# A change to a kernel

A Trainium2 kernel in raw Bass. Each change is traced through the code before it is run; then its result is given, and at the end why.

## The inputs

From the reference program:

~~~python
kernel_name = 'mk_cond_seq_d4_seqx_r4_b946c6'
~~~

The reference program's inputs, by name, type and shape:

~~~text
x: float32 [4, 512, 256]
cond_1024: float32 [4, 256]
L0_cond_norm1_w: float32 [256]
L0_cond_film1_w: float32 [256, 512]
L0_cond_film1_b: float32 [512]
L0_cond_q_w: float32 [256, 256]
L0_cond_q_b: float32 [256]
L0_cond_k_w: float32 [256, 256]
L0_cond_k_b: float32 [256]
L0_cond_v_w: float32 [256, 256]
L0_cond_v_b: float32 [256]
L0_cond_proj_w: float32 [256, 256]
L0_cond_proj_b: float32 [256]
L0_cond_norm2_w: float32 [256]
L0_cond_film2_w: float32 [256, 512]
L0_cond_film2_b: float32 [512]
L0_cond_mlp_w1: float32 [256, 1024]
L0_cond_mlp_b1: float32 [1024]
L0_cond_mlp_w2: float32 [1024, 256]
L0_cond_mlp_b2: float32 [256]
L1_cond_mat_qkv_w: float32 [768, 256]
L1_cond_q_bias: float32 [256]
L1_cond_v_bias: float32 [256]
L1_cond_scale_mul: float32 [1, 16, 1, 1]
L1_cond_proj_w: float32 [256, 256]
L1_cond_proj_b: float32 [256]
L1_cond_ada_w: float32 [1536, 256]
L1_cond_ada_b: float32 [1536]
L1_cond_fc1_w: float32 [1024, 256]
L1_cond_fc1_b: float32 [1024]
L1_cond_fc2_w: float32 [256, 1024]
L1_cond_fc2_b: float32 [256]
L2_cond_Wqkv: float32 [256, 768]
L2_cond_bqkv: float32 [768]
L2_cond_Wproj: float32 [256, 256]
L2_cond_bproj: float32 [256]
L2_cond_W1: float32 [256, 1024]
L2_cond_b1: float32 [1024]
L2_cond_W2: float32 [1024, 256]
L2_cond_b2: float32 [256]
L2_cond_Wt: float32 [256, 1536]
L2_cond_bt: float32 [1536]
L2_cond_g1: float32 [256]
L2_cond_be1: float32 [256]
L2_cond_g2: float32 [256]
L2_cond_be2: float32 [256]
L3_cond_ln_g: float32 [256]
L3_cond_ln_b: float32 [256]
L3_cond_Wg: float32 [256, 256]
L3_cond_bg: float32 [256]
L3_cond_Wb: float32 [256, 256]
L3_cond_bb: float32 [256]
L3_cond_Wqkv: float32 [768, 256]
L3_cond_bqkv: float32 [768]
L3_cond_Wp: float32 [256, 256]
L3_cond_bp: float32 [256]
L3_cond_W1: float32 [1024, 256]
L3_cond_b1: float32 [1024]
L3_cond_W2: float32 [256, 1024]
L3_cond_b2: float32 [256]
~~~

## The kernel

This version passes the check below. Parts that the changes do not touch are left out, as marked.

~~~python
from contextlib import ExitStack
import concourse.bass as bass
from concourse import mybir
F32 = mybir.dt.float32
F32R = mybir.dt.float32r
ALU = mybir.AluOpType
ACT = mybir.ActivationFunctionType
AX_X = mybir.AxisListType.X
LAYERS, BATCH, TOK, DIM, HID = 4, 4, 512, 256, 1024
HEADS, HD = 16, 16
P = 128
CH = DIM // P
TT = TOK // P
MT = HID // P
UNITS = HEADS // 4
JOBS = LAYERS * BATCH
TICKS = UNITS * TT
RING = 3
BLK = 64
KS = 3 * HD
EPS = (1e-6, 1e-6, 1e-5, 1e-5)
SCALE = (DIM ** -0.5, 1.0, HD ** -0.5, 1.0)
C_Q, C_K, C_V, C_B1, C_MB, C_G, C_BE, N_COL = 0, 2, 4, 6, 14, 22, 26, 30
R_PB, R_FB, R_GB, R_QK, R_SM, R_LG, R_LB = 0, 1024, 1792, 3328, 3840, 3856, 4112
N_ROW = 4368
def layer(j):
    return j // BATCH
def batch(j):
    return j % BATCH
def multi(j):
    return layer(j) > 0
def plan_steps():
    plan = []
    def add(kind, a, i=0):
        plan.append((kind, a, i))
    def prep(j):
        at = {t: [] for t in range(TICKS)}
        if j >= JOBS:
            return at
        at[0] += [("stat1", j, 0)]
        at[1] += [("norm1", j, 0)]
        at[2] += [("hT1", j, c) for c in range(CH)]
        at[4] += [("v", j, i) for i in range(2)]
        if layer(j) == 1:
            at[4] += [("qktok", j, t) for t in range(TT)]
            at[5] += [("qkss", j, t) for t in range(TT)]
            at[6] += [("qknorm", j, t) for t in range(TT)]
            at[7] += [(x, j, i) for i in range(2) for x in "qk"] + [("stack", UNITS * j, 0)]
            at[8] += [("stack", UNITS * j + 1, 0)]
        else:
            at[4] += [(x, j, i) for i in range(2) for x in "qk"]
            if multi(j):
                at[5] += [("stack", UNITS * j, 0)]
                at[8] += [("stack", UNITS * j + 1, 0)]
        if multi(j):
            at[12] += [("stack", UNITS * j + 2, 0)]
        return at
    def post(j):
        at = {t: [] for t in range(TICKS)}
        if j < 0:
            return at
        if multi(j):
            at[2] += [("oT1", j, c) for c in range(TT)]
            at[3] += [("oT2", j, c) for c in range(CH)]
        at[5] += [("proj", j, i) for i in range(2)]
        at[6] += [("stat2", j, 0)]
        at[7] += [("norm2", j, 0)]
        if layer(j) < LAYERS - 1:
            at[8] += [("hT2", j, c) for c in range(CH)]
            at[9] += [("fc1", j, m) for m in range(MT)]
            at[11] += [("fc2", j, 0)]
            at[12] += [("fc2", j, 1)]
        else:
            at[8] += [("final", j, t) for t in range(TT)]
        return at
    def max_tick(u, c):
        if u < UNITS * JOBS:
            for n in range(4):
                add("max", u, 4 * c + n)
            if c == TT - 1:
                add("shift", u)
    add("load_mod", 0)
    add("load_qkv", 0)
    add("load_post", 0)
    add("mod", 0)
    add("load_mod", 1)
    first = prep(0)
    for t in range(TICKS):
        for s in first[t]:
            plan.append(s)
    for w in range(JOBS + 1):
        before, after = post(w - 1), prep(w + 1)
        for t in range(TICKS):
            if w < JOBS:
                g, c = divmod(t, TT)
                if multi(w):
                    if t == 0:
                        add("stack", UNITS * w + 3)
                    add("scores", UNITS * w + g, c)
                elif t < TT:
                    add("scores0", w, t)
                u = UNITS * w + g + 2
                if u >= UNITS * BATCH:
                    max_tick(u, c)
            if w < JOBS and not multi(w):
                if 2 <= t < 2 + TT:
                    add("pT0", w, t - 2)
                if t in (7, 8):
                    add("av0", w, t - 7)
            if t > 0 and w < JOBS and multi(w):
                add("av", UNITS * w + (t - 1) // TT, (t - 1) % TT)
            if t == 0 and w > BATCH:
                add("av", UNITS * w - 1, TT - 1)
            if t == 3 and w in (BATCH - 1, BATCH):
                add("vones", w + 1)
            for s in before[t] + after[t]:
                plan.append(s)
            if w < JOBS:
                if t == 13 and multi(w):
                    add("gate", w)
                if t == 14 and batch(w) == 2 and layer(w) < LAYERS - 1:
                    add("mod", layer(w) + 1)
                if t == 11 and batch(w) == 2 and layer(w) < LAYERS - 1:
                    add("load_qkv", layer(w) + 1)
                if t == 13 and batch(w) == 0 and multi(w) :
                    add("load_post", layer(w))
                if t == 15 and batch(w) == 2 and layer(w) < LAYERS - 2:
                    add("load_mod", layer(w) + 2)
                if t == 15 and batch(w) == 3 and layer(w) < LAYERS - 1:
                    add("load_gate", layer(w) + 1)
    return plan
PLAN = plan_steps()
RINGED = ("hT1", "v", "qktok", "q", "k", "max", "shift", "oT1", "oT2", "proj", "hT2", "fc1",
          "fc2", "gate", "mod", "pT0", "av0")
NTH, USE, USES = {}, {}, []
_count = {}
for _s in PLAN:
    _count[_s[0]] = _count.get(_s[0], 0) + 1
    NTH[_s] = _count[_s[0]]
    if _s[0] in RINGED:
        USE[_s] = len(USES)
        USES.append(_s)
def nth(kind, a, i=0):
    return NTH[(kind, a, i)]
def use(kind, a, i=0):
    return USE[(kind, a, i)] + 1
def cond_blocks_kernel(nc, x, cond, cols, rows, wqkv, wp, w1, w2, wmod, wgate, out):
    x_v = x.rearrange("b (t p) d -> p b t d", p=P)
    out_v = out.rearrange("b (t p) d -> p b t d", p=P)
    with ExitStack() as ctx:
        def sb(name, shape, dt=F32):
            return ctx.enter_context(nc.sbuf_tensor(name, shape, dt))
        def sem(name):
            return ctx.enter_context(nc.semaphore(name))
        X = sb("X", [P, BATCH * TT, DIM])
# ... lines 156 to 163 left out
        wqkv_s = sb("wqkv_s", [P, CH, 3 * DIM])
# ... lines 165 to 177 left out
        qk = sb("qk", [P, 4, TOK])
# ... lines 179 to 183 left out
        SQ = [sb(f"SQ{i}", [P, 2, TOK], F32R) for i in range(4)]
        SK = [sb(f"SK{i}", [P, 2, TOK], F32R) for i in range(4)]
        VW = HEADS * (HD + 1)
        V = [sb(f"V{i}", [P, TT, VW + 16]) for i in range(2)]
        probs = sb("probs", [P, 4, 2 * TOK])
# ... lines 189 to 205 left out
        ST = [ctx.enter_context(nc.psum_tensor(f"ST{i}", [P, 2 * TOK], F32)) for i in range(2)]
        AVB = ctx.enter_context(nc.psum_tensor("AVB", [P, TOK], F32))
        ring = [ctx.enter_context(nc.psum_tensor(f"ring{i}", [P, TOK], F32)) for i in range(RING)]
        def bank(kind, a, i=0):
            return ring[USE[(kind, a, i)] % RING]
        kinds = sorted({s[0] for s in PLAN if not s[0].startswith("load") and s[0] != "stack"})
        done = {k: sem("done_" + k) for k in kinds}
        pe_ring = sem("pe_ring")
        pe_scores = sem("pe_scores")
        pe_av = sem("pe_av")
# ... lines 216 to 230 left out
        in_qkv, in_post, in_mod, in_gate = sem("in_qkv"), sem("in_post"), sem("in_mod"), sem("in_gate")
        out_sem = sem("out_sem")
        dve_seq, act_seq, pool_seq = sem("dve_seq"), sem("act_seq"), sem("pool_seq")
        const_ready = sem("const_ready")
        cond_ready = sem("cond_ready")
        e_ready = sem("e_ready")
        def post_loads(l):
            return 3 if l < LAYERS - 1 else 1
        POST_IN = [16 * sum(post_loads(i) for i in range(l + 1)) for l in range(LAYERS)]
        def STACK_IN(u):
            return 16 * 12 * ((u - UNITS * BATCH) // 4 + 1)
        def SHIFT_IN(u):
            return 16 * 2 * ((u - UNITS * BATCH) // 2 + 1)
        def slot_free(eng, u):
            if u - 4 >= UNITS * BATCH:
                eng.wait_ge(pe_scores, 2 * nth("scores", u - 4, TT - 1))
        def unit_job(u):
            return u // UNITS
        def wcond(l):
            return condS if l in (1, 2) else condT
        block = ctx.enter_context(nc.Block())
        @block.sync
        def _(sp):
            sp.dma_start(colv[:, :, :], cols).then_inc(small_in, 16)
            sp.dma_start(condT[:, :, :], cond.rearrange("(c p) b -> p c b", p=P)).then_inc(small_in, 16)
            sp.dma_start(rowv[:, :], rows.partition_broadcast(P)).then_inc(small_in, 16)
            for b in range(BATCH):
                sp.dma_start(X[:, b * TT:(b + 1) * TT, :], x_v[:, b]).then_inc(x_in[b], 16)
            for kind, a, i in PLAN:
                if kind == "load_qkv":
                    if a > 0:
                        j = (a - 1) * BATCH + 3
                        sp.wait_ge(pe_ring, use("qktok", j, 3) if a == 2 else use("k", j, 1))
                    sp.dma_start(wqkv_s[:, :, :], wqkv[a].rearrange("(c p) n -> p c n", p=P)).then_inc(in_qkv, 16)
                elif kind == "load_post":
                    if a > 0:
                        sp.wait_ge(pe_ring, use("fc2", a * BATCH - 1, 1))
                    sp.dma_start(wp_s[:, :, :], wp[a].rearrange("(c p) n -> p c n", p=P)).then_inc(in_post, 16)
                    if a < LAYERS - 1:
                        sp.dma_start(w1_s[:, :, :], w1[a].rearrange("(c p) n -> p c n", p=P)).then_inc(in_post, 16)
                        sp.dma_start(w2_s[:, :, :], w2[a].rearrange("(m p) n -> p m n", p=P)).then_inc(in_post, 16)
                elif kind == "load_mod":
                    if a > 0:
                        sp.wait_ge(pe_ring, use("mod", a - 1))
                    sp.dma_start(wmod_s[:, :, :], wmod[a].rearrange("(c p) n -> p c n", p=P)).then_inc(in_mod, 16)
                elif kind == "load_gate":
                    if a > 1:
                        sp.wait_ge(pe_ring, use("gate", a * BATCH - 1))
                    sp.dma_start(wgate_s[:, :, :], wgate[a - 1].rearrange("(c p) n -> p c n", p=P)).then_inc(in_gate, 16)
                elif kind == "stack":
                    j, g = divmod(a, UNITS)
                    sp.wait_ge(done["k"], nth("k", j, 1))
                    sp.wait_ge(done["q"], nth("q", j, 1))
                    slot_free(sp, a)
                    sp.wait_ge(const_ready, 1)
                    for stack, parts in ((SQ[a % 4], (qh, ql, qh)), (SK[a % 4], (kh, kh, kl))):
                        for r, part in enumerate(parts):
                            for par in range(2):
                                src = part[2 * HD * g + HD * par:2 * HD * g + HD * par + HD, :, :]
                                dst = stack[BLK * par + HD * r:BLK * par + HD * r + HD, :, :]
                                sp.dma_start(dst.bitcast(F32), src.bitcast(F32)).then_inc(stacked[a % 4], 16)
                elif kind == "shift":
                    sp.wait_ge(done["shift"], nth("shift", a))
                    for par in range(2):
                        d = SQ[a % 4][BLK * par + KS:BLK * par + KS + 1, :, :]
                        dst = bass.AP(d.tensor, d.offset, [[2 * TOK, 1], [P, 8], [1, P]]).bitcast(F32)
                        s = cT[8 * par:8 * par + 8, a % 2, :]
                        src = bass.AP(s.tensor, s.offset, [[2 * P, 8], [P, 1], [1, P]]).bitcast(F32)
                        sp.dma_start(dst, s.bitcast(F32)).then_inc(shifted[a % 2], 16)
                elif kind == "final":
                    sp.wait_ge(done["final"], nth("final", a, i))
                    sp.dma_start(out_v[:, batch(a), i], tok2[:, i, :]).then_inc(out_sem, 16)
            sp.wait_ge(out_sem, 16 * BATCH * TT)
        @block.tensor
        def _(pe):
            def claim(kind, a, i):
                n = USE[(kind, a, i)]
                if n >= RING:
                    k, b, m = USES[n - RING]
                    pe.wait_ge(done[k], nth(k, b, m))
                return ring[n % RING]
            pe.wait_ge(const_ready, 1)
            pe.wait_ge(small_in, 48)
            for kind, a, i in PLAN:
                o = claim(kind, a, i) if kind in RINGED else None
                mm = None
                if kind == "mod":
                    pe.wait_ge(in_mod, 16 * (a + 1))
                    pe.wait_ge(cond_ready, 1)
                    for m in range(8 if a < LAYERS - 1 else 4):
                        for c in range(CH):
                            mm = pe.matmul(o[:, BATCH * m:BATCH * m + BATCH], wmod_s[:, c, m * P:(m + 1) * P],
                                           wcond(a)[:, c, :], start=(c == 0), stop=(c == CH - 1))
                elif kind == "gate":
                    pe.wait_ge(in_gate, 16 * layer(a))
                    for c in range(CH):
                        mm = pe.matmul(o[:, :], wcond(layer(a))[:, c, batch(a):batch(a) + 1].to_broadcast([P, P]),
                                       wgate_s[:, c, :], start=(c == 0), stop=(c == CH - 1))
                elif kind in ("hT1", "hT2"):
                    src = tok1 if kind == "hT1" else tok2
                    norm = "norm1" if kind == "hT1" else "norm2"
                    pe.wait_ge(done[norm], nth(norm, a))
                    for t in range(TT):
                        mm = pe.transpose(o[:, t * P:(t + 1) * P], src[:, t, i * P:(i + 1) * P], ident[:, :])
                elif kind == "v":
                    pe.wait_ge(done["hT1"], nth("hT1", a, CH - 1))
                    pe.wait_ge(in_qkv, 16 * (layer(a) + 1))
                    for t in range(2):
                        for c in range(CH):
                            tok = (2 * i + t) * P
                            mm = pe.matmul(o[:, t * DIM:(t + 1) * DIM], hT[:, c, tok:tok + P],
                                           wqkv_s[:, c, 2 * DIM:3 * DIM], start=(c == 0), stop=(c == CH - 1))
                elif kind == "qktok":
                    for c in range(CH):
                        mm = pe.matmul(o[:, :], hT[:, c, i * P:(i + 1) * P], wqkv_s[:, c, 0:2 * DIM],
                                       start=(c == 0), stop=(c == CH - 1))
                elif kind in ("q", "k"):
                    off = DIM * (kind == "k") + i * P
                    if layer(a) == 1:
                        pe.wait_ge(done["qknorm"], nth("qknorm", a, TT - 1))
                        for t in range(TT):
                            mm = pe.transpose(o[:, t * P:(t + 1) * P], qk[:, t, off:off + P], ident[:, :])
                    else:
                        for c in range(CH):
                            mm = pe.matmul(o[:, :], wqkv_s[:, c, off:off + P], hT[:, c, :],
                                           start=(c == 0), stop=(c == CH - 1))
                elif kind == "max":
                    if i == 0:
                        pe.wait_ge(stacked[a % 4], STACK_IN(a))
                    n, c = i % 4, i // 4
                    r = BLK * (n % 2)
                    mm = pe.matmul(o[:, :], SQ[a % 4][r:r + KS, n // 2, c * P:(c + 1) * P],
                                   SK[a % 4][r:r + KS, n // 2, :], start=True, stop=True)
                elif kind == "shift":
                    pe.wait_ge(done["max"], nth("max", a, 15))
                    mm = pe.transpose(o[0:16, 0:P], m16[:, a % 2, :], ident[:, :])
                elif kind == "scores":
                    t = nth("scores", a, i) - 1
                    if i == 0:
                        pe.wait_ge(shifted[a % 2], SHIFT_IN(a))
                    for h in range(2):
                        if t >= 1:
                            pe.wait_ge(done["scores"], 2 * (t - 1) + h + 1)
                        else:
                            pe.wait_ge(done["scores0"], nth("scores0", BATCH - 1, TT - 1))
                        for par in range(2):
                            r = BLK * par
                            mm = pe.matmul(ST[h][:, par * TOK:(par + 1) * TOK],
                                           SK[a % 4][r:r + KS + 1, h, i * P:(i + 1) * P],
                                           SQ[a % 4][r:r + KS + 1, h, :], start=True, stop=True)
                        mm.then_inc(pe_scores, 1)
                    continue
                elif kind == "av":
                    j, g = divmod(a, UNITS)
                    t = nth("av", a, i) - 1
                    if i == 0:
                        pe.wait_ge(done["v"], nth("v", j, 1))
                        if t > 0:
                            pe.wait_ge(unit_out, t // TT)
                    for n in range(4):
                        if n % 2 == 0:
                            pe.wait_ge(done["scores"], 2 * t + n // 2 + 1)
                        h = 4 * g + n
                        mm = pe.matmul(AVB[32 * n:32 * n + 32, :], V[j % 2][:, i, (HD + 1) * h:(HD + 1) * h + 32],
                                       probs[:, (2 * t + n // 2) % 4, (n % 2) * TOK:(n % 2 + 1) * TOK],
                                       start=(i == 0), stop=(i == TT - 1))
                    mm.then_inc(pe_av, 1)
                    continue
                elif kind == "scores0":
# ... lines 400 to 405 left out
                    for c in range(CH):
                        mm = pe.matmul(ST[t % 2][:, 0:TOK], qk[:, c, i * P:(i + 1) * P], qk[:, 2 + c, :],
                                       start=(c == 0), stop=(c == CH - 1))
                    mm.then_inc(pe_s0, 1)
                    continue
                elif kind == "pT0":
                    pe.wait_ge(done["scores0"], nth("scores0", a, i))
                    for t in range(TT):
                        mm = pe.transpose(o[:, t * P:(t + 1) * P], probs[:, i, t * P:(t + 1) * P], ident[:, :])
                elif kind == "av0":
                    pe.wait_ge(done["pT0"], nth("pT0", a, TT - 1))
                    pe.wait_ge(done["v"], nth("v", a, 1))
                    for t in range(TT):
# ... lines 419 to 424 left out
                elif kind == "oT2":
                    pe.wait_ge(done["oT1"], nth("oT1", a, TT - 1))
                    for t in range(TT):
                        mm = pe.transpose(o[:, t * P:(t + 1) * P], tok2[:, t, i * P:(i + 1) * P], ident[:, :])
                elif kind == "proj":
                    if multi(a):
                        pe.wait_ge(done["oT2"], nth("oT2", a, CH - 1))
                    else:
                        pe.wait_ge(done["av0"], nth("av0", a, 1))
                    pe.wait_ge(in_post, POST_IN[layer(a)])
                    for t in range(2):
# ... lines 436 to 445 left out
                elif kind == "fc2":
                    pe.wait_ge(done["fc1"], nth("fc1", a, MT - 1))
                    for t in range(2):
                        tok = (2 * i + t) * P
# ... lines 450 to 452 left out
                if mm is not None:
                    mm.then_inc(pe_ring, 1)
        @block.scalar
        def _(act):
            act.wait_ge(small_in, 48)
            act.activation(condE[:, :, :], condT[:, :, :], ACT.Exp, scale=-1.0).then_inc(e_ready, 1)
            act.wait_ge(cond_ready, 1)
            act.activation(smrow[:, :], smrow[:, :], ACT.Exp).then_inc(e_ready, 1)
            for kind, a, i in PLAN:
                if kind in ("hT1", "hT2"):
                    l, b, second = layer(a), batch(a), kind == "hT2"
                    act.wait_ge(pe_ring, use(kind, a, i))
                    act.wait_ge(done["mod"], nth("mod", l))
                    n = 2 * second + i
                    if not second and a > 0 and i == 0:
                        act.wait_ge(pe_ring, use("qktok", a - 1, TT - 1) if layer(a - 1) == 1 else use("k", a - 1, 1))
                    if second and i == 0:
                        act.wait_ge(pe_ring, use("proj", a, 1))
                        if a > 0:
                            act.wait_ge(pe_ring, use("fc1", a - 1, MT - 1))
                    dst = postT if second else hT
                    act.activation(dst[:, i, :], bank(kind, a, i)[:, :], ACT.Identity,
                                   bias=modb[:, l % 2, n, b:b + 1], scale=mods[:, l % 2, n, b:b + 1]
                                   ).then_inc(done[kind], 1)
                elif kind == "v":
                    act.wait_ge(pe_ring, use(kind, a, i))
                    if i == 0 and a >= 2:
                        if multi(a - 2):
                            act.wait_ge(pe_av, nth("av", UNITS * (a - 1) - 1, TT - 1))
                        else:
                            act.wait_ge(pe_ring, use("av0", a - 2, 1))
                    src = bank(kind, a, i)
                    if multi(a):
                        if layer(a) == 1 and batch(a) < 2 and i == 0:
                            act.wait_ge(done["vones"], batch(a) + 1)
                        for t in range(2):
                            dst = V[a % 2][:, 2 * i + t, 0:VW].rearrange("p (h e) -> p h e", e=HD + 1)[:, :, 0:HD]
# ... lines 490 to 495 left out
                elif kind == "qktok":
                    t = nth(kind, a, i) - 1
                    act.wait_ge(done["qktok"], t + 1)
                    if t >= 1:
                        act.wait_ge(ss_ready, t)
                    act.activation(sq[:, :], qk[:, i, :], ACT.Square).then_inc(sq_ready, 1)
                elif kind in ("q", "k"):
                    l = layer(a)
                    act.wait_ge(pe_ring, use(kind, a, i))
                    col = (C_Q if kind == "q" else C_K) + i
                    if l == 0:
                        if a > 0:
                            act.wait_ge(pe_s0, nth("scores0", a - 1, TT - 1))
                        act.activation(qk[:, 2 * (kind == "k") + i, :], bank(kind, a, i)[:, :], ACT.Identity,
                                       bias=colv[:, l, col:col + 1]).then_inc(done[kind], 1)
                    else:
                        if a > BATCH:
                            for g in range(UNITS):
                                act.wait_ge(stacked[g], STACK_IN(UNITS * (a - 1) + g))
                        hi = qh if kind == "q" else kh
                        if l == 1:
                            act.activation(hi[:, i, :], bank(kind, a, i)[:, :], ACT.Copy).then_inc(hi_ready, 1)
                        else:
                            act.activation(hi[:, i, :], bank(kind, a, i)[:, :], ACT.Identity,
                                           bias=colv[:, l, col:col + 1]).then_inc(hi_ready, 1)
                elif kind == "scores":
                    t = nth("scores", a, i) - 1
                    for h in range(2):
                        act.wait_ge(pe_scores, 2 * t + h + 1)
                        if t >= 2:
                            act.wait_ge(pe_av, t - 1)
                        elif t == 0 and h == 0:
                            act.wait_ge(pe_ring, use("pT0", BATCH - 1, TT - 1))
                        act.activation(probs[:, (2 * t + h) % 4, :], ST[h][:, :], ACT.Exp,
                                       scale=SCALE[layer(unit_job(a))]).then_inc(done["scores"], 1)
                elif kind == "scores0":
                    t = nth("scores0", a, i) - 1
                    act.wait_ge(nb_ready, t + 1)
                    if t >= TT:
                        act.wait_ge(pe_ring, use("pT0", a - 1, i))
                    act.activation(probs[:, i, 0:TOK], ST[t % 2][:, 0:TOK], ACT.Exp, bias=nb0[:, i:i + 1],
                                   scale=SCALE[0], accum_out=sum0[:, i:i + 1]).then_inc(exp0, 1)
                elif kind == "pT0":
                    act.wait_ge(pe_ring, use(kind, a, i))
                    if a > 1:
                        act.wait_ge(pe_ring, use("fc2", a - 2, 1))
                    if a > 0:
                        act.wait_ge(pe_ring, use("av0", a - 1, 1))
                    act.activation(gT[:, 0:TT, i * P:(i + 1) * P],
                                   bank(kind, a, i)[:, :].rearrange("p (k q) -> p k q", k=TT),
# ... lines 546 to 552 left out
                elif kind == "av" and i == TT - 1:
                    act.wait_ge(pe_av, nth("av", a, i))
                    j, g = divmod(a, UNITS)
                    if g == 0 and j > BATCH:
                        act.wait_ge(pe_ring, use("oT1", j - 1, TT - 1))
                    if g == 2 and j == BATCH:
                        act.wait_ge(pe_ring, use("proj", j - 1, 1))
                    act.activation(oU[:, g, :], AVB[:, :], ACT.Copy).then_inc(unit_out, 1)
                elif kind == "oT2":
                    l = layer(a)
                    act.wait_ge(pe_ring, use(kind, a, i))
                    if i == 0 and layer(a - 1) < LAYERS - 1:
                        act.wait_ge(pe_ring, use("fc1", a - 1, MT - 1))
                    elif i == 0:
                        act.wait_ge(pe_ring, use("proj", a - 1, 1))
                    act.activation(postT[:, i, :], bank(kind, a, i)[:, :], ACT.Identity,
                                   bias=colv[:, l, C_V + i:C_V + i + 1],
                                   scale=(1.0 if l < LAYERS - 1 else DIM ** -0.5)).then_inc(done[kind], 1)
                elif kind == "fc1":
                    act.wait_ge(pe_ring, use(kind, a, i))
                    if i == 0:
                        if a > 0:
                            act.wait_ge(pe_ring, use("fc2", a - 1, 1))
                        if a + 1 < BATCH:
                            act.wait_ge(pe_ring, use("av0", a + 1, 1))
                    act.activation(gT[:, i, :], bank(kind, a, i)[:, :], ACT.Gelu,
                                   bias=colv[:, layer(a), C_B1 + i:C_B1 + i + 1]).then_inc(done[kind], 1)
        @block.vector
        def _(dve):
            n_seq = [0]
            def link(ins):
                n_seq[0] += 1
                ins.then_inc(dve_seq, 1)
                dve.wait_ge(dve_seq, n_seq[0])
# ... lines 587 to 596 left out
            for kind, a, i in PLAN:
                if kind == "mod":
# ... lines 599 to 606 left out
                    for s in range(n // 4):
# ... lines 608 to 614 left out
                        ins = nc.vector.tensor_tensor(modb[:, q, 2 * s:2 * s + 2, :], sc, sh, ALU.add)
                    ins.then_inc(done["mod"], 1)
                elif kind == "vones":
                    dve.wait_ge(pe_ring, use("av0", a - 2, 1))
                    nc.vector.memset(V[a % 2][:, :, :], 1.0).then_inc(done[kind], 1)
                elif kind == "gate":
                    l, b = layer(a), batch(a)
                    dve.wait_ge(pe_ring, use(kind, a))
                    if l >= 2:
                        dve.wait_ge(done["fc2"], nth("fc2", a - BATCH, 1))
                    nc.vector.tensor_tensor(gates[:, b, :], bank(kind, a)[:, :],
                                            rowv[:, R_GB + 512 * (l - 1):R_GB + 512 * l], ALU.add
                                            ).then_inc(done["gate"], 1)
                elif kind in ("stat1", "stat2"):
                    w = int(kind == "stat2")
# ... lines 630 to 634 left out
                    else:
                        dve.wait_ge(done["fc2"], nth("fc2", a - BATCH, 1))
                    for t in range(TT):
                        ins = nc.vector.bn_stats(stats[:, w, t, :], X[:, TT * b + t, :])
# ... lines 639 to 646 left out
                elif kind in ("norm1", "norm2"):
# ... lines 648 to 651 left out
                    if w:
                        if multi(a):
                            dve.wait_ge(pe_ring, use("oT2", a, CH - 1))
                        if a > 0 and not multi(a):
                            dve.wait_ge(pe_ring, use("hT2", a - 1, CH - 1))
                    elif a > 0:
                        dve.wait_ge(pe_ring, use("hT1", a - 1, CH - 1))
                    for t in range(TT):
                        if l == 0:
# ... lines 661 to 666 left out
                elif kind == "qktok":
                    dve.wait_ge(pe_ring, use(kind, a, i))
                    if a == BATCH:
                        dve.wait_ge(pe_s0, nth("scores0", BATCH - 1, TT - 1))
                    else:
                        dve.wait_ge(pe_ring, use("k", a - 1, 1))
# ... lines 673 to 676 left out
                    if a > BATCH and i == 0:
                        dve.wait_ge(done["qkss"], nth("qkss", a - 1, TT - 1))
                    nc.vector.tensor_reduce(ss[:, i, :], sq[:, :].rearrange("p (h d) -> p h d", d=HD),
                                            AX_X, ALU.add).then_inc(ss_ready, 1)
                elif kind == "qknorm":
                    dve.wait_ge(done["qkss"], nth("qkss", a, i))
                    r = rs[:, i, :].unsqueeze(2).to_broadcast([P, 2 * HEADS, HD])
                    v = qk[:, i, :].rearrange("p (h d) -> p h d", d=HD)
# ... lines 685 to 699 left out
                elif kind == "max":
# ... lines 701 to 703 left out
                    if i == 0 and a - 2 >= UNITS * BATCH:
                        dve.wait_ge(pe_ring, use("shift", a - 2))
                    nc.vector.tensor_reduce(m16[:, a % 2, col:col + 1], bank(kind, a, i)[:, :], AX_X, ALU.max,
                                            negate=True).then_inc(done["max"], 1)
                elif kind == "shift":
                    dve.wait_ge(pe_ring, use(kind, a))
                    if a - 2 >= UNITS * BATCH:
                        dve.wait_ge(shifted[a % 2], SHIFT_IN(a - 2))
                    nc.vector.tensor_copy(cT[:, a % 2, :], bank(kind, a)[0:16, 0:P]).then_inc(done["shift"], 1)
                elif kind == "scores0":
                    t = nth(kind, a, i) - 1
# ... lines 715 to 722 left out
                    nc.vector.tensor_scalar(probs[:, i, 0:TOK], probs[:, i, 0:TOK], rc0[:, i:i + 1], None,
                                            ALU.mult).then_inc(done["scores0"], 1)
                elif kind == "oT1":
                    dve.wait_ge(pe_ring, use(kind, a, i))
# ... lines 727 to 735 left out
                elif kind in ("proj", "fc2"):
# ... lines 737 to 740 left out
                    elif a > 0 and layer(a - 1) < LAYERS - 1:
                        dve.wait_ge(done["fc2"], nth("fc2", a - 1, i))
                    elif a > 0:
                        dve.wait_ge(done["proj"], nth("proj", a - 1, i))
# ... lines 745 to 749 left out
        def _(pool):
            n_seq = [0]
            def link(ins):
                n_seq[0] += 1
                ins.then_inc(pool_seq, 1)
                pool.wait_ge(pool_seq, n_seq[0])
# ... lines 756 to 759 left out
            for kind, a, i in PLAN:
# ... lines 761 to 769 left out
                elif kind == "qkss":
                    pool.wait_ge(ss_ready, nth(kind, a, i))
                    pool.wait_ge(e_ready, 2)
                    if a > BATCH:
                        pool.wait_ge(done["qknorm"], nth("qknorm", a - 1, i))
                    link(nc.gpsimd.tensor_scalar(ss[:, i, :], ss[:, i, :], 1e-24, None, ALU.max))
                    link(nc.gpsimd.tensor_tensor(rs[:, i, :], ss[:, i, :], mhalf[:, :], ALU.pow))
                    nc.gpsimd.tensor_tensor(rs[:, i, 0:HEADS], rs[:, i, 0:HEADS], smrow[:, :], ALU.mult
                                            ).then_inc(done[kind], 1)
                elif kind in ("proj", "fc2"):
                    l, b = layer(a), batch(a)
                    pool.wait_ge(y1 if kind == "proj" else y2, nth(kind, a, i))
                    if l in (1, 2):
                        pool.wait_ge(done["gate"], nth("gate", a))
                        off = 0 if kind == "proj" else DIM
                        g = gates[:, b, off:off + DIM].unsqueeze(1).to_broadcast([P, 2, DIM])
# ... lines 786 to 792 left out
                    if l == LAYERS - 1 and i == 0:
                        pool.wait_ge(done["gate"], nth("gate", a))
                        gm, bt = gates[:, b, 0:DIM], gates[:, b, DIM:2 * DIM]
                        if True:
# ... lines 797 to 807 left out
def kernel(**inputs):
# ... lines 809 to 813 left out
    def regroup(w):
        return w.reshape(HEADS, HD, 3, -1).transpose(2, 0, 1, 3).reshape(3 * DIM, -1)
    def parts(w, order):
        return np.concatenate([w[..., DIM * n:DIM * (n + 1)] for n in order], axis=-1)
    def by_unit(w, blocks):
        out = [w[..., DIM * n:DIM * (n + 1)] for n in range(w.shape[-1] // DIM)]
        for n in range(blocks):
            v = out[n].reshape(-1, UNITS, 2, 2, HD).transpose(0, 2, 1, 3, 4)
            out[n] = v.reshape(w.shape[:-1] + (DIM,))
        return np.concatenate(out, axis=-1)
# ... lines 824 to 858 left out
    for name, a in host.items():
        a = np.ascontiguousarray(a)
        arrays[f"in_{name}"] = a
        args.append(nc.dram_tensor(f"in_{name}", a.shape, mybir.dt.from_np(a.dtype), kind="ExternalInput").ap())
    out = nc.dram_tensor("out", (BATCH, TOK, DIM), F32, kind="ExternalOutput").ap()
# ... lines 864 to 867 left out
~~~

## The check

Each version is built for the chip and then run in the instruction-level simulator with its race detector on. The run must end, and the outputs must be finite and agree with the reference within bounds. A version can fail by a data race, a semaphore race, a deadlock, NaN or inf, wrong values, a read of memory that it has not written, or a refusal by the build. The simulator fills memory that was never written with NaN and refuses most reads of bytes that still belong to an earlier tile.

## Change 1, to the kernel above

~~~diff
--- before.py
+++ after.py
@@ -40,19 +40,17 @@
         at[0] += [("stat1", j, 0)]
         at[1] += [("norm1", j, 0)]
         at[2] += [("hT1", j, c) for c in range(CH)]
-        at[4] += [("v", j, i) for i in range(2)]
         if layer(j) == 1:
-            at[4] += [("qktok", j, t) for t in range(TT)]
-            at[5] += [("qkss", j, t) for t in range(TT)]
-            at[6] += [("qknorm", j, t) for t in range(TT)]
-            at[7] += [(x, j, i) for i in range(2) for x in "qk"] + [("stack", UNITS * j, 0)]
+            at[3] += [("qktok", j, t) for t in range(TT)] + [("qkss", j, t) for t in range(TT)]
+            at[4] += [("qknorm", j, t) for t in range(TT)]
+            at[5] += [(x, j, i) for i in range(2) for x in "qk"]
+        else:
+            at[3] += [("q", j, 0), ("k", j, 0)]
+            at[4] += [("q", j, 1), ("k", j, 1)]
+        at[6] += [("v", j, i) for i in range(2)]
+        if multi(j):
+            at[5] += [("stack", UNITS * j, 0)]
             at[8] += [("stack", UNITS * j + 1, 0)]
-        else:
-            at[4] += [(x, j, i) for i in range(2) for x in "qk"]
-            if multi(j):
-                at[5] += [("stack", UNITS * j, 0)]
-                at[8] += [("stack", UNITS * j + 1, 0)]
-        if multi(j):
             at[12] += [("stack", UNITS * j + 2, 0)]
         return at
     def post(j):
@@ -60,25 +58,30 @@
         if j < 0:
             return at
         if multi(j):
-            at[2] += [("oT1", j, c) for c in range(TT)]
-            at[3] += [("oT2", j, c) for c in range(CH)]
+            at[1] += [("oT1", j, c) for c in range(TT)]
+            at[2] += [("oT2", j, c) for c in range(CH)]
         at[5] += [("proj", j, i) for i in range(2)]
         at[6] += [("stat2", j, 0)]
         at[7] += [("norm2", j, 0)]
         if layer(j) < LAYERS - 1:
             at[8] += [("hT2", j, c) for c in range(CH)]
-            at[9] += [("fc1", j, m) for m in range(MT)]
-            at[11] += [("fc2", j, 0)]
-            at[12] += [("fc2", j, 1)]
+            at[9] += [("fc1", j, m) for m in range(MT // 2)]
+            at[10] += [("fc1", j, m) for m in range(MT // 2, MT)]
+            at[12] += [("fc2", j, 0)]
+            at[13] += [("fc2", j, 1)]
         else:
             at[8] += [("final", j, t) for t in range(TT)]
         return at
-    def max_tick(u, c):
-        if u < UNITS * JOBS:
-            for n in range(4):
-                add("max", u, 4 * c + n)
-            if c == TT - 1:
-                add("shift", u)
+    def weave(attention, maxima, rest):
+        if not attention or not maxima:
+            plan.extend(attention + maxima + rest)
+            return
+        cut = len(rest) // 2
+        scores, av = attention[:2], attention[2:]
+        parts = [scores[:1], maxima[:1], scores[1:], maxima[1:2], rest[:cut], maxima[2:3], av,
+                 rest[cut:], maxima[3:]]
+        for part in parts:
+            plan.extend(part)
     add("load_mod", 0)
     add("load_qkv", 0)
     add("load_post", 0)
@@ -86,47 +89,50 @@
     add("load_mod", 1)
     first = prep(0)
     for t in range(TICKS):
-        for s in first[t]:
-            plan.append(s)
+        plan.extend(first[t])
     for w in range(JOBS + 1):
         before, after = post(w - 1), prep(w + 1)
         for t in range(TICKS):
+            rest = before[t] + after[t]
+            attention, maxima = [], []
+            g, c = divmod(t, TT)
+            if w < JOBS and multi(w):
+                if t == 0:
+                    add("stack", UNITS * w + 3)
+                attention += [("scores", UNITS * w + g, 2 * c + h) for h in range(2)]
+            if t > 0 and w < JOBS and multi(w):
+                attention += [("av", UNITS * w + (t - 1) // TT, (t - 1) % TT)]
+            if t == 0 and w > BATCH:
+                attention += [("av", UNITS * w - 1, TT - 1)]
+            u = UNITS * w + g + 2
+            if UNITS * BATCH <= u < UNITS * JOBS:
+                maxima = [("max", u, 4 * c + n) for n in range(4)]
+                if c == TT - 1:
+                    maxima += [("shift", u, 0)]
+            if w < BATCH:
+                if t < TT:
+                    rest = [("scores0", w, t)] + rest
+                if 2 <= t < 2 + TT:
+                    rest = [("pT0", w, t - 2)] + rest
+                if t in (7, 8):
+                    rest = [("av0", w, t - 7)] + rest
+            if t == 3 and w in (BATCH - 1, BATCH):
+                rest = [("vones", w + 1, 0)] + rest
             if w < JOBS:
-                g, c = divmod(t, TT)
-                if multi(w):
-                    if t == 0:
-                        add("stack", UNITS * w + 3)
-                    add("scores", UNITS * w + g, c)
-                elif t < TT:
-                    add("scores0", w, t)
-                u = UNITS * w + g + 2
-                if u >= UNITS * BATCH:
-                    max_tick(u, c)
-            if w < JOBS and not multi(w):
-                if 2 <= t < 2 + TT:
-                    add("pT0", w, t - 2)
-                if t in (7, 8):
-                    add("av0", w, t - 7)
-            if t > 0 and w < JOBS and multi(w):
-                add("av", UNITS * w + (t - 1) // TT, (t - 1) % TT)
-            if t == 0 and w > BATCH:
-                add("av", UNITS * w - 1, TT - 1)
-            if t == 3 and w in (BATCH - 1, BATCH):
-                add("vones", w + 1)
-            for s in before[t] + after[t]:
-                plan.append(s)
+                last = layer(w) == LAYERS - 1
+                if t == 11 and multi(w):
+                    rest += [("gate", w, 0)]
+                if t == 14 and batch(w) == 2 and not last:
+                    rest += [("mod", layer(w) + 1, 0)]
+            weave(attention, maxima, rest)
             if w < JOBS:
-                if t == 13 and multi(w):
-                    add("gate", w)
-                if t == 14 and batch(w) == 2 and layer(w) < LAYERS - 1:
-                    add("mod", layer(w) + 1)
-                if t == 11 and batch(w) == 2 and layer(w) < LAYERS - 1:
+                if t == 7 and batch(w) == 2 and not last:
                     add("load_qkv", layer(w) + 1)
-                if t == 13 and batch(w) == 0 and multi(w) :
+                if t == 14 and batch(w) == 0 and multi(w):
                     add("load_post", layer(w))
                 if t == 15 and batch(w) == 2 and layer(w) < LAYERS - 2:
                     add("load_mod", layer(w) + 2)
-                if t == 15 and batch(w) == 3 and layer(w) < LAYERS - 1:
+                if t == 15 and batch(w) == 3 and not last:
                     add("load_gate", layer(w) + 1)
     return plan
 PLAN = plan_steps()
@@ -243,7 +249,7 @@
             return 16 * 2 * ((u - UNITS * BATCH) // 2 + 1)
         def slot_free(eng, u):
             if u - 4 >= UNITS * BATCH:
-                eng.wait_ge(pe_scores, 2 * nth("scores", u - 4, TT - 1))
+                eng.wait_ge(pe_scores, nth("scores", u - 4, 2 * TT - 1))
         def unit_job(u):
             return u // UNITS
         def wcond(l):
@@ -260,7 +266,7 @@
                 if kind == "load_qkv":
                     if a > 0:
                         j = (a - 1) * BATCH + 3
-                        sp.wait_ge(pe_ring, use("qktok", j, 3) if a == 2 else use("k", j, 1))
+                        sp.wait_ge(pe_ring, use("v", j, 1))
                     sp.dma_start(wqkv_s[:, :, :], wqkv[a].rearrange("(c p) n -> p c n", p=P)).then_inc(in_qkv, 16)
                 elif kind == "load_post":
                     if a > 0:
@@ -314,6 +320,9 @@
             for kind, a, i in PLAN:
                 o = claim(kind, a, i) if kind in RINGED else None
                 mm = None
+                if kind in ("q", "k", "qktok", "v"):
+                    pe.wait_ge(done["hT1"], nth("hT1", a, CH - 1))
+                    pe.wait_ge(in_qkv, 16 * (layer(a) + 1))
                 if kind == "mod":
                     pe.wait_ge(in_mod, 16 * (a + 1))
                     pe.wait_ge(cond_ready, 1)
@@ -333,8 +342,6 @@
                     for t in range(TT):
                         mm = pe.transpose(o[:, t * P:(t + 1) * P], src[:, t, i * P:(i + 1) * P], ident[:, :])
                 elif kind == "v":
-                    pe.wait_ge(done["hT1"], nth("hT1", a, CH - 1))
-                    pe.wait_ge(in_qkv, 16 * (layer(a) + 1))
                     for t in range(2):
                         for c in range(CH):
                             tok = (2 * i + t) * P
@@ -365,20 +372,19 @@
                     pe.wait_ge(done["max"], nth("max", a, 15))
                     mm = pe.transpose(o[0:16, 0:P], m16[:, a % 2, :], ident[:, :])
                 elif kind == "scores":
-                    t = nth("scores", a, i) - 1
+                    n, c, h = nth("scores", a, i) - 1, i // 2, i % 2
                     if i == 0:
                         pe.wait_ge(shifted[a % 2], SHIFT_IN(a))
-                    for h in range(2):
-                        if t >= 1:
-                            pe.wait_ge(done["scores"], 2 * (t - 1) + h + 1)
-                        else:
-                            pe.wait_ge(done["scores0"], nth("scores0", BATCH - 1, TT - 1))
-                        for par in range(2):
-                            r = BLK * par
-                            mm = pe.matmul(ST[h][:, par * TOK:(par + 1) * TOK],
-                                           SK[a % 4][r:r + KS + 1, h, i * P:(i + 1) * P],
-                                           SQ[a % 4][r:r + KS + 1, h, :], start=True, stop=True)
-                        mm.then_inc(pe_scores, 1)
+                    if n >= 2:
+                        pe.wait_ge(done["scores"], n - 1)
+                    else:
+                        pe.wait_ge(done["scores0"], nth("scores0", BATCH - 1, TT - 1))
+                    for par in range(2):
+                        r = BLK * par
+                        mm = pe.matmul(ST[h][:, par * TOK:(par + 1) * TOK],
+                                       SK[a % 4][r:r + KS + 1, h, c * P:(c + 1) * P],
+                                       SQ[a % 4][r:r + KS + 1, h, :], start=True, stop=True)
+                    mm.then_inc(pe_scores, 1)
                     continue
                 elif kind == "av":
                     j, g = divmod(a, UNITS)
@@ -465,7 +471,7 @@
                     act.wait_ge(done["mod"], nth("mod", l))
                     n = 2 * second + i
                     if not second and a > 0 and i == 0:
-                        act.wait_ge(pe_ring, use("qktok", a - 1, TT - 1) if layer(a - 1) == 1 else use("k", a - 1, 1))
+                        act.wait_ge(pe_ring, use("v", a - 1, 1))
                     if second and i == 0:
                         act.wait_ge(pe_ring, use("proj", a, 1))
                         if a > 0:
@@ -519,15 +525,14 @@
                             act.activation(hi[:, i, :], bank(kind, a, i)[:, :], ACT.Identity,
                                            bias=colv[:, l, col:col + 1]).then_inc(hi_ready, 1)
                 elif kind == "scores":
-                    t = nth("scores", a, i) - 1
-                    for h in range(2):
-                        act.wait_ge(pe_scores, 2 * t + h + 1)
-                        if t >= 2:
-                            act.wait_ge(pe_av, t - 1)
-                        elif t == 0 and h == 0:
-                            act.wait_ge(pe_ring, use("pT0", BATCH - 1, TT - 1))
-                        act.activation(probs[:, (2 * t + h) % 4, :], ST[h][:, :], ACT.Exp,
-                                       scale=SCALE[layer(unit_job(a))]).then_inc(done["scores"], 1)
+                    n = nth("scores", a, i) - 1
+                    act.wait_ge(pe_scores, n + 1)
+                    if n >= 4:
+                        act.wait_ge(pe_av, n // 2 - 1)
+                    elif n == 0:
+                        act.wait_ge(pe_ring, use("pT0", BATCH - 1, TT - 1))
+                    act.activation(probs[:, n % 4, :], ST[n % 2][:, :], ACT.Exp,
+                                   scale=SCALE[layer(unit_job(a))]).then_inc(done["scores"], 1)
                 elif kind == "scores0":
                     t = nth("scores0", a, i) - 1
                     act.wait_ge(nb_ready, t + 1)
~~~

### Trace

1. The diff, in order.
 - `prep`: q/k/qktok/qkss/qknorm move earlier and v moves to tick 6. This touches hT, wqkv_s, qk, ss/rs and V.
 - `post`: oT1 and oT2 move to ticks 1 and 2, fc1 is split over 9 and 10, and fc2 moves to 12 and 13.
 - `weave` replaces `max_tick`.
 - Main loop: scores becomes 8 entries per unit, gate moves to t=11, load_qkv to t=7 and load_post to t=14.
 - `slot_free` uses `nth("scores", u - 4, 2 * TT - 1)`.
 - load_qkv and the hT overwrite wait on `use("v", ..., 1)`.
 - PE waits for hT1 and in_qkv before q, k, qktok and v.
 - PE and ACT scores are re-indexed (ST, probs, pe_scores, pe_av).

2. Plan completeness. `attention` holds two scores with i=2c+h, so i runs 0..7, then at most one av. At w=4, t=0 it holds only two scores. At w=16, t=0 it is `[av(63,3)]` with empty maxima (u=66 is above 63), and `weave` extends plainly. With both lists present, the parts give scores0, max0, scores1, max1, half of rest, max2, av, the other half, then max3 and shift. Nothing is lost or duplicated. For w=3, g=2, u=16 is the first max unit; w=15, g=1 gives u=63, the last. Keys such as `("gate", w, 0)` match `use(kind, a)`.

3. PE scores and ST. n is 0-based; job 4, unit 16 starts at n=0. n=0 and n=1 wait for the last scores0. n=2 waits done["scores"]>=1, which is the Exp of n=0, the last reader of ST[0]. n=9 waits 8, the Exp of n=7 from ST[1]. Eight entries per unit keep h=i%2 equal to n%2. The last, n=383, waits 382, whose final increment is entry 381. ST reuse closes.

4. probs. ACT n writes slot n%4. At n=4 it waits pe_av>=1, and av index 0 read slots 0 and 1. At n=5 the same value covers slot 1. At n=10 it waits 4, so av 3 (slots 6%4=2 and 3) is finished. n=0 waits for pT0(3,3), and the in-order ACT queue carries that to 1..3. PE av index t waits done["scores"]>=2t+1 and 2t+2, which still matches one increment per half. av of chunk T-2 sits at tick T-1, before the scores of chunk T, so there is no cycle.

5. slot_free: nth(scores,u-4,7) counts single entries, and pe_scores rises once per entry. Unit 20 waits for 8, all of unit 16. max(u-4) precedes those scores on PE, where the Trainium skill (TensorE page) says matmuls start and complete in program order. stack(4j), at tick 5 of window j-1, needs scores from ticks 0..3; 4j+1 at 8 needs 4..7; 4j+2 at 12 needs 8..11; 4j+3 at the next t=0 needs 12..15. All come earlier.

6. Are stacks ready for max? max(4j) starts at t=8 (stack at 5), 4j+1 at t=12 (stack at 8), 4j+2 at t=0 of window j (stack at 12 before), and 4j+3 at t=4 (stack at 0). The shift of u follows its 16 maxima and precedes scores(u) by more than a unit. shift(u+2) depends on PE maxima after scores(u,0), so the shared `shifted[a % 2]` cannot be raised early past that wait. Semaphore use closes.

7. hT. Is v now the last reader? In every layer qktok or q/k precede v in the plan, and layer 1's q/k transposes read qk. `act.wait_ge(pe_ring, use("v", a - 1, 1))` therefore covers all readers. The removed v waits are now in the common prelude, so q at tick 3 waits for done["hT1"] and in_qkv itself. The first q/qktok no longer depends on v having run before it.

8. wqkv_s. load_qkv(l+1) at w batch 2, t=7 waits for v(w+1,1), placed at tick 6 of that window. For l+1=2, w=6 and j=7: v(7,1) is the last layer-1 reader. In the first layer, w=2 and j=3 likewise. The q/k of job 8 (w=7, tick 3) wait 48. Closes.

9. qk tile. Layer 0 q(a,0) at tick 3 waits pe_s0 for scores0(a-1,3). In the tick the list becomes `pT0(w,1), scores0(w,3), q, k`, so scores0 comes first. For job 4, vones, pT0, scores0(3,3) then qktok; the DVE waits pe_s0 at a==BATCH. Later qktok waits for k(a-1,1). No inversion.

10. A wait to check: ACT qktok t waits ss_ready>=t, which DVE raises in its own qktok(t-1), earlier in the plan. Can the weave make a cycle? At w=5, t=3, rest is 4 qktok + 4 qkss, cut=4, so max2 and av lie between. PE max2 claims qktok1's bank, released by DVE's done["qktok"]. av waits on Exp of tick 2, earlier on ACT. DVE's reduces, which raise ss_ready, come in its qktok steps, before max2 and av. At w=4 vones makes 9 entries, cut=4: vones, qktok0..2, max2, av, qktok3. max2 claims qktok0 and qktok3 claims qktok1, both released by DVE. ACT, at qktok1, has already done both scores of the tick; it waits there for DVE's add in qktok1 and reduce in qktok0, and that reduce needs from ACT only the Square in qktok0. Inside qktok, Square(t) follows ss_ready t. At w=3, pT0(3,1) and scores0(3,3) are ahead of qktok on all engines. No deadlock.

11. The split. ACT q/k wait `STACK_IN(UNITS * (a - 1) + g)` for g=0..3; the latest, stack(4(a-1)+3), is issued at t=0 of window a-1, before tick 3. qh/kh are therefore not overwritten early. Order q0,k0,q1,k1 is the same, so hi_ready counting is unchanged. The DVE lines for the low part are left out.

12. V. v(a) at tick 6 waits for av(4(a-1)-1,3), which is at t=0 of window a-1, or for av0(a-2,1) earlier. vones (tick 3) is ahead of v(4) and v(5). av(4a,0) at tick 1 of window a waits for v. Closes.

13. oT1 at tick 1. av(4w-1,3) is in tick 0 and ACT's copy into oU has the same place. oT1's PE lines are left out, but a wait on that unit_out count would be met. The next oU overwrite, g=0 at t=4, waits for oT1(j-1,3) at tick 1. oT2 at tick 2 waits fc1(a-1,7) of the previous window, tick 10, before writing postT.

14. MLP and loads. fc1 halves keep m=0..7, and fc2 at 12 waits for the last. gT: fc1(a,0) at tick 9 waits for av0(a+1,1) at tick 8; pT0(a) waits for fc2(a-2,1) in the previous window. load_post at t=14 waits for fc2(4a-1,1) at t=13. gate(w) at t=11 precedes load_gate at t=15, and its gates[b] overwrite waits for done fc2(a-4). load_mod at t=15 follows mod at t=14.

15. Ring: every claim goes through `USES[n - RING]`, recomputed from the plan, and readers use `bank` from the same index; consumers' done counts use NTH. Mixing kinds cannot misplace a bank.

16. No fault found. Left-out parts (partly left out: kernel) hold the DVE low-part and oT1 waits and some aliases. The riskiest new access is ACT overwriting hT while v moved last; it is closed by the wait on `use("v", a - 1, 1)`. Next is the `ss_ready` wait in qktok, closed by step 10. The forecast is a pass, with the unseen lines as the residual risk.

Verdict before the run: it passes the check (chance of passing: 86 in 100).

### Result

The version passed the check.

## Why change 1 passed

A near version failed with a data race:

~~~text
RaceCondition: Single-core race (core 0)
READ(wqkv_s) without proper synchronization with prior op WRITE(wqkv_s) that updates in_qkv to 16, but this READ only waited on in_qkv >= 0. The prior op is SDMA packets on HWDGE queue of SP (qSPDynamicHW) engines 0,1,2,3,4,5,6,7,8,9,10,11,12,13,14,15 (#8 on engine 0).
Prior Instruction I-60 :  SP DMACopy out=[dt.float32@wqkv_s_set:[[1536, 128], [768, 2], [1, 768]]] in=[dt.float32@in_wqkv_set:[[768, 128], [98304, 2], [1, 768]]] queue=qSPDynamicHW mode=Copy oob_is_err=True cce_op=AluOpType.bypass single_packet=False ant_dge_precooked=True  update:S[in_qkv]+=16
[cut]
~~~

From that version to this one:

~~~diff
--- before.py
+++ after.py
@@ -321,4 +321,7 @@
                 o = claim(kind, a, i) if kind in RINGED else None
                 mm = None
+                if kind in ("q", "k", "qktok", "v"):
+                    pe.wait_ge(done["hT1"], nth("hT1", a, CH - 1))
+                    pe.wait_ge(in_qkv, 16 * (layer(a) + 1))
                 if kind == "mod":
                     pe.wait_ge(in_mod, 16 * (a + 1))
@@ -340,6 +343,4 @@
                         mm = pe.transpose(o[:, t * P:(t + 1) * P], src[:, t, i * P:(i + 1) * P], ident[:, :])
                 elif kind == "v":
-                    pe.wait_ge(done["hT1"], nth("hT1", a, CH - 1))
-                    pe.wait_ge(in_qkv, 16 * (layer(a) + 1))
                     for t in range(2):
                         for c in range(CH):
@@ -471,5 +472,5 @@
                     n = 2 * second + i
                     if not second and a > 0 and i == 0:
-                        act.wait_ge(pe_ring, use("qktok", a - 1, TT - 1) if layer(a - 1) == 1 else use("k", a - 1, 1))
+                        act.wait_ge(pe_ring, use("v", a - 1, 1))
                     if second and i == 0:
                         act.wait_ge(pe_ring, use("proj", a, 1))
~~~

The new plan puts `qktok` at tick 3 and `q` and `k` at ticks 3 and 4 (tick 5 in layer 1), and moves `v` to tick 6. In the starting kernel `v` came first, and its two waits also covered those kinds, because PE takes its waits in program order.

Now the first `q` reads `hT` and `wqkv_s` before any `v` has run. The shared prelude protects it: `pe.wait_ge(done["hT1"], nth("hT1", a, CH - 1))` and `pe.wait_ge(in_qkv, 16 * (layer(a) + 1))`. For layer 0 the second asks for 16, exactly what the first load of `wqkv_s` adds.

The near version kept both waits under `elif kind == "v":`. Its message says that a READ of `wqkv_s` "only waited on in_qkv >= 0" after an SP write that updates `in_qkv` to 16. The reader is not printed; it is likely the first `q` matmul.

The rule comes from the message: a read of DMA-written bytes needs proper synchronization with that DMA, here a wait on its increment. The Trainium skill's DMA page agrees that only the full 16 means the data has landed.

At the other end `v` is now the last reader of `hT`, so ACT overwrites it only after `use("v", a - 1, 1)`. The near version waited there for `k` or `qktok`, which come before `v`; but its wait on `use(kind, a, i)` for `hT1`, which PE runs after `v(a-1,1)`, still covered `v`. Its run stopped at the race printed.

The trace in hindsight. The forecast was right. Step 7 decided it: it saw that `q` and `qktok` no longer depend on `v` having run, that the prelude carries both waits, and that `v` is now the last reader of `hT`. Step 8 closed the reload of `wqkv_s`, with 48 for job 8.

Steps 11 and 13 leaned on left-out lines for the DVE low part and PE's `oT1`. The pass settles these doubts for the simulator, along with the `ss_ready` wait of step 10. It settles nothing about the chip.

To carry over. When a plan change moves one kind of step behind others that read the same buffers, check that its load and producer waits move to the new first reader, and that the overwrite wait covers the new last reader.
